# A change to a kernel

A Trainium2 kernel in raw Bass. Each change is traced through the code before it is run; then its result is given, and at the end why.

## The reference

~~~python
import numpy as np
import jax
import jax.numpy as jnp
def _softmax(x, axis=-1):
    return jax.nn.softmax(x, axis=axis)
def _gelu(x):
    return jax.nn.gelu(x, approximate=True)
def _silu(x):
    return jax.nn.silu(x)
def _sigmoid(x):
    return jax.nn.sigmoid(x)
def _layernorm(x, axis=-1, eps=1e-05):
    m = jnp.mean(x, axis=axis, keepdims=True)
    v = jnp.var(x, axis=axis, keepdims=True)
    return (x - m) / jnp.sqrt(v + eps)
def _scatter_add(tgt, idx, src, axis=0):
    return tgt.at[idx].add(src)
def _segment_sum(src, seg, n):
    return jax.ops.segment_sum(src, seg, n)
kernel_name = 'mk_adj_preln_d1_adj_r2_99074b'
def setup_inputs(seed: int=0):
    np.random.seed(seed)
    _w = jnp.asarray
    def _rec_inputs():
        import jax
        import jax.numpy as jnp
        _gk = jax.random.key(seed)
        x = -0.0005207 + 1.001 * jax.random.normal(jax.random.fold_in(_gk, 1), (4096, 256), jnp.float32)
        _a = jax.random.bernoulli(jax.random.fold_in(_gk, 2), 0.000488281, (4096, 4096))
        _a = jnp.logical_or(_a, jnp.swapaxes(_a, -1, -2))
        _a = jnp.logical_or(_a, jnp.eye(4096, dtype=bool))
        _af = _a.astype(jnp.float32)
        _af = _af * jax.random.uniform(jax.random.fold_in(_gk, 3), (4096, 4096), jnp.float32, 0.05, 5.41998)
        adj = _af
        return (x, adj)
    x, adj = _rec_inputs()
    def _L0_gnn_setup():
        import jax, jax.numpy as jnp
        import numpy as np
        N = 2048
        DIM_IN = 256
        DIM_Q = 256
        DIM_K = 256
        N_GRAPHS = 32
        key = jax.random.key(seed)
        ks = jax.random.split(key, 9)
        x = jax.random.normal(ks[0], (N, DIM_IN), dtype=jnp.float32)
        b = jax.random.normal(ks[1], (N, N), dtype=jnp.float32)
        edge_encoding = jax.random.normal(ks[2], (N, N), dtype=jnp.float32)
        ptr = jnp.arange(N_GRAPHS + 1, dtype=jnp.int64) * (N // N_GRAPHS)
        s_in = 1.0 / np.sqrt(DIM_IN)
        Wq = jax.random.normal(ks[3], (DIM_Q, DIM_IN), dtype=jnp.float32) * s_in
        bq = jnp.zeros((DIM_Q,), dtype=jnp.float32)
        Wk = jax.random.normal(ks[4], (DIM_K, DIM_IN), dtype=jnp.float32) * s_in
        bk = jnp.zeros((DIM_K,), dtype=jnp.float32)
        Wv = jax.random.normal(ks[5], (DIM_K, DIM_IN), dtype=jnp.float32) * s_in
        bv = jnp.zeros((DIM_K,), dtype=jnp.float32)
        return {'x': x, 'b': b, 'edge_encoding': edge_encoding, 'ptr': ptr, 'Wq': Wq, 'bq': bq, 'Wk': Wk, 'bk': bk, 'Wv': Wv, 'bv': bv}
    _L0_gnn_all = _L0_gnn_setup()
    _L0_gnn_in = {k: v for k, v in _L0_gnn_all.items() if k in ('ptr', 'Wq', 'bq', 'Wk', 'bk', 'Wv', 'bv')}
    del _L0_gnn_all
    return {'x': x, 'adj': adj, 'L0_gnn_ptr': _L0_gnn_in['ptr'], 'L0_gnn_Wq': _L0_gnn_in['Wq'], 'L0_gnn_bq': _L0_gnn_in['bq'], 'L0_gnn_Wk': _L0_gnn_in['Wk'], 'L0_gnn_bk': _L0_gnn_in['bk'], 'L0_gnn_Wv': _L0_gnn_in['Wv'], 'L0_gnn_bv': _L0_gnn_in['bv']}
def reference(x, adj, L0_gnn_ptr, L0_gnn_Wq, L0_gnn_bq, L0_gnn_Wk, L0_gnn_bk, L0_gnn_Wv, L0_gnn_bv):
    import jax
    import jax.numpy as jnp
    def _L0_gnn_ref(x, b, edge_encoding, ptr, Wq, bq, Wk, bk, Wv, bv):
        import jax, jax.numpy as jnp
        import numpy as np
        N = 2048
        DIM_IN = 256
        DIM_Q = 256
        DIM_K = 256
        N_GRAPHS = 32
        n = x.shape[0]
        graph_id = jnp.searchsorted(ptr, jnp.arange(n), side='right') - 1
        mask = graph_id[:, None] == graph_id[None, :]
        query = x @ Wq.T + bq
        key = x @ Wk.T + bk
        value = x @ Wv.T + bv
        scale = 1.0 / jnp.sqrt(jnp.float32(query.shape[-1]))
        a = jnp.where(mask, query @ key.T * scale, 0.0)
        scores = (a + b + edge_encoding) * jnp.where(mask, 1.0, -1000000.0)
        softmax = jax.nn.softmax(scores, axis=-1) * mask
        return softmax @ value
    h = jnp.maximum(_layernorm(x, axis=-1), 0.0)
    x = x + _L0_gnn_ref(h, adj, adj, L0_gnn_ptr, L0_gnn_Wq, L0_gnn_bq, L0_gnn_Wk, L0_gnn_bk, L0_gnn_Wv, L0_gnn_bv)
    return x
_drawn_inputs = setup_inputs
def setup_inputs(seed=0):
    import zlib
    import numpy as np
    out = dict(_drawn_inputs(seed))
    spreads = {'L0_gnn_bq': (0.0, 0.8), 'L0_gnn_bk': (0.0, 0.8), 'L0_gnn_bv': (0.0, 0.1)}
    factors = {}
    for name, (base, spread) in spreads.items():
        noise = np.random.default_rng([zlib.crc32(name.encode()), seed]).standard_normal(out[name].shape)
        drawn = base * np.exp(spread * noise) if base else spread * noise
        out[name] = jnp.asarray(drawn.astype(out[name].dtype))
    for name, factor in factors.items():
        out[name] = (out[name] * factor).astype(out[name].dtype)
    return out
~~~

## The kernel

This version passes the check below. Parts that the changes do not touch are left out, as marked.

~~~python
from contextlib import ExitStack
import concourse.bass as bass
from concourse import mybir
P = 128
BIG = 3.0e38
FAR = 1.0e30
FARTHEST = 1.5e38
OFF_SCALE = 2.0e6
EPS = 1e-5
ALU = mybir.AluOpType
ACT = mybir.ActivationFunctionType
AX = mybir.AxisListType
# ... lines 13 to 15 left out
def build_program(nc, x, adj, ptr, Wq, bq, Wk, bk, Wv, bv, out):
    N, D = x.shape
    H = N // 2
    NT = H // P
    NG = ptr.shape[0]
    GS = H // (ptr.shape[0] - 1)
    KD = D // P
    CH = 512
    NC = H // CH
# ... lines 25 to 27 left out
    DU = D + 1
    SC = 1.0 / float(D) ** 0.5
    with ExitStack() as ctx:
        def sb(name, shape, dt=F32, to=ctx):
            return to.enter_context(nc.sbuf_tensor(name, shape, dt))
        def ps(name):
            return ctx.enter_context(nc.psum_tensor(name, [P, 512], F32))
        def sem(name):
            return ctx.enter_context(nc.semaphore(name))
        def sem2(name):
            return [sem(name + "0"), sem(name + "1")]
        score_bank = [ps(f"score_bank{i}") for i in range(3)]
        turn_bank = [ps(f"turn_bank{i}") for i in range(2)]
# ... lines 41 to 47 stand in the diff
        WvT = sb("WvT", [P, KD, DU])
        bias_row = sb("bias_row", [P, DU])
        c_col = sb("c_col", [P, KD])
        c_wide = sb("c_wide", [P, KD, P])
        ident = sb("ident", [P, P])
        cap = sb("cap", [P, P])
        floor = sb("floor", [P, P])
        bq_col = sb("bq_col", [P, KD])
        bk_col = sb("bk_col", [P, KD])
        half = sb("half", [P, 1])
# ... lines 58 to 67 stand in the diff
        path = sb("path", [P, 1], I32)
        moments = sb("moments", [P, 2, 6])
# ... lines 70 to 72 left out
        xn = sb("xn", [P, 2, D])
        hT = sb("hT", [P, 2, KD, P])
        V32 = sb("V32", [P, 2, DU])
        Qs = sb("Qs", [P, 2, KD, P])
        out_s = sb("out_s", [P, 2, D])
        with ExitStack() as regular:
            adj_big = [sb(f"adj_big{i}", [P, N], to=regular) for i in range(2)]
            adj_small = [sb(f"adj_small{i}", [P, N], to=regular) for i in range(2)]
            hT_hi = sb("hT_hi", [P, KD, H], F32R, to=regular)
            hT_lo = sb("hT_lo", [P, KD, H], F32R, to=regular)
            V_hi = sb("V_hi", [P, NT, D], F32R, to=regular)
            V_lo = sb("V_lo", [P, NT, D], F32R, to=regular)
            u_big = sb("u_big", [P, NT], to=regular)
            PT32 = sb("PT32", [P, 2, CH], to=regular)
            PT_hi = sb("PT_hi", [P, NC, CH], F32R, to=regular)
            PT_lo = sb("PT_lo", [P, NC, CH], F32R, to=regular)
            G_hi = sb("G_hi", [P, KD, D], F32R, to=regular)
            G_lo = sb("G_lo", [P, KD, D], F32R, to=regular)
# ... lines 91 to 98 left out
            sum_s = sb("sum_s", [P, 2, 5], to=regular)
            sum_b = sb("sum_b", [P, 2, 5], to=regular)
# ... lines 101 to 107 stand in the diff
            g_V = sb("g_V", [P, N // P, DU], to=general)
            g_graph = sb("g_graph", [P, N], to=general)
# ... lines 110 to 114 left out
            g_ptr = sb("g_ptr", [P, NG], to=general)
            g_row = sb("g_row", [P, 3], to=general)
# ... lines 117 to 123 stand in the diff
        path_known = sem("path_known")
        w_wide = sem("w_wide")
        const_ready = sem("const_ready")
        ident_ready = sem("ident_ready")
        prep_psum = sem("prep_psum")
        prep_done = sem("prep_done")
        c_done = sem("c_done")
        c_spread = sem("c_spread")
        G_psum = sem("G_psum")
        G_step = sem("G_step")
        g_clear = sem("g_clear")
        moments_done = sem2("moments_done")
        mean_done = sem2("mean_done")
# ... lines 137 to 153 stand in the diff
        adj_s_in = sem2("adj_s_in")
        x_s_in = sem2("x_s_in")
# ... lines 156 to 188 left out
        b_probs = sem2("b_probs")
        b_tpsum = sem2("b_tpsum")
# ... lines 191 to 196 stand in the diff
        b_stored = sem2("b_stored")
        g_ids = sem("g_ids")
        g_graphs = sem("g_graphs")
        g_adj_in = sem("g_adj_in")
        g_step = sem("g_step")
        g_exp = sem("g_exp")
        g_spsum = sem("g_spsum")
        g_tpsum = sem("g_tpsum")
        g_turned = sem("g_turned")
        g_opsum = sem("g_opsum")
        g_out = sem("g_out")
# ... lines 208 to 215 stand in the diff
            eng.wait_ge(path_known, 1)
            return eng.value_load(path[0:1, 0:1], min_val=0, max_val=1) == 1
        def fixed(eng, value):
            return value if isinstance(value, int) else eng.to_reg(value)
        def alternate(eng, count, body):
            last = count // 2 - 1
            body(0, 0, None, 0)
            with eng.Fori(0, last) as it:
                body(it, 1, it, it + 1)
                body(it + 1, 0, it, it + 1)
            body(last, 1, last, None)
        block = ctx.enter_context(nc.Block())
        @block.sync
        def _(sp):
            sp.dma_start(ptr_row[:], ptr.rearrange("(a d) -> a d", a=1).broadcast_to([P, NG])
                         ).then_inc(ptr_in, 16)
            for w, dst in ((Wq, Wq_sb), (Wk, Wk_sb), (Wv, Wv_sb)):
                sp.dma_start(dst, w.rearrange("(c p) d -> p c d", p=P)).then_inc(w_in, 16)
            sp.dma_start(bq_col[:], bq.rearrange("(c p) -> p c", p=P),
                         allow_slow_non_contiguous=True).then_inc(w_in, 16)
            sp.dma_start(bk_col[:], bk.rearrange("(c p) -> p c", p=P),
# ... lines 237 to 245 stand in the diff
                    n = u * 2 + q
                    sp.wait_ge(adj_s_free[q], u + 1)
                    sp.dma_start(adj_small[q][:], adj[bass.ds(n * P, P), :]).then_inc(adj_s_in[q], 16)
                    sp.wait_ge(s_out[q], u + 1)
                    sp.dma_start(x_small[:, q, :], x[bass.ds(n * P, P), :]).then_inc(x_s_in[q], 16)
                    sp.wait_ge(adj_b_free[q], u + 1)
                    sp.dma_start(adj_big[q][:], adj[bass.ds(n * P + H, P), :]).then_inc(adj_b_in[q], 16)
                with sp.Fori(0, NT // 2) as u:
                    load(u, 0)
                    load(u, 1)
            with sp.Else():
                def g_rows_of(a, t):
                    return a[bass.ds(t * P, P), :]
                sp.dma_start(x_small[:, 0, :], g_rows_of(x, 0)).then_inc(x_s_in[0], 16)
                with sp.Fori(1, GT) as t:
                    sp.wait_ge(xn_ready[0], t)
                    sp.dma_start(x_small[:, 0, :], g_rows_of(x, t)).then_inc(x_s_in[0], 16)
                sp.wait_ge(g_graphs, 1)
                sp.dma_start(g_adj[:], g_rows_of(adj, 0)).then_inc(g_adj_in, 16)
                sp.dma_start(x_small[:, 1, :], g_rows_of(x, 0)).then_inc(g_x_in, 16)
                with sp.Fori(1, GT) as t:
                    sp.wait_ge(g_out, t)
                    sp.dma_start(g_rows_of(out, t - 1), out_s[:, 0, :]).then_inc(g_stored, 16)
                    sp.wait_ge(g_stored, t * 16)
                    sp.dma_start(g_adj[:], g_rows_of(adj, t)).then_inc(g_adj_in, 16)
                    sp.dma_start(x_small[:, 1, :], g_rows_of(x, t)).then_inc(g_x_in, 16)
                sp.wait_ge(g_out, GT)
                sp.dma_start(g_rows_of(out, GT - 1), out_s[:, 0, :]).then_inc(g_stored, 16)
                sp.wait_ge(g_stored, GT * 16)
        @block.scalar
        def _(act):
# ... lines 277 to 290 stand in the diff
                    act.activation(hT_hi[:, :, bass.ds((u * 2 + q) * 2 * P, 2 * P)],
                                   src.rearrange("p (c d) -> p c d", c=KD), ACT.Relu
                                   ).then_inc(p_hi[q], 1)
# ... lines 294 to 304 stand in the diff
                    act.wait_ge(b_qpsum[q], u + 1)
                    for c in range(KD):
                        last = act.activation(Qb32[:, c, :], m1[:, c * P:(c + 1) * P], ACT.Identity,
                                              bias=c_col[:, c:c + 1])
                    last.then_inc(b_q32[q], 1)
                q_big(0, 0)
                def turn_in_small(u, q):
                    act.wait_ge(s_turned[q], u + 1)
                    act.activation(hT[:, q].rearrange("p c d -> p (c d)"), m1[:, 0:D], ACT.Relu
# ... lines 314 to 320 left out
                def exp_big(q, i):
                    act.activation(probs[:, i * H // 2:(i + 1) * H // 2],
                                   adj_big[q][:, H + i * H // 2:H + (i + 1) * H // 2], ACT.Exp,
                                   bias=bound_b[:, q, 5:6], scale=-1.0,
                                   accum_out=sum_b[:, q, i:i + 1]).then_inc(b_probs[q], 1)
                def body(u, q, up, un):
                    act.wait_ge(s_stat[q], u + 1)
                    act.activation(diag[:, q, :], diag[:, q, :], ACT.Exp, bias=bound_s[:, q, 1:2],
                                   scale=-1.0, accum_out=sum_s[:, q, 0:1]).then_inc(s_probs[q], 1)
# ... lines 330 to 333 left out
                    act.copy(PsT[:, q, :], m1[:, 0:P]).then_inc(s_pT[q], 1)
# ... lines 335 to 340 left out
                    for c in range(NC):
                        act.wait_ge(b_tpsum[q], u * NC + (c + 1))
                        if up is not None:
                            act.wait_ge(b_pv[1 - q], up * NC + (c + 1))
# ... lines 345 to 347 left out
                        elif up is not None:
                            act.wait_ge(b_pT[1 - q], up * NC + (c + 3))
                        act.copy(PT32[:, c % 2, :], turn_bank[c % 2][:]).then_inc(b_pT32[q], 1)
                    act.activation(adj_big[q][:, 0:H], adj_big[q][:, 0:H], ACT.Exp,
                                   bias=bound_b[:, q, 6:7], scale=-1.0,
# ... lines 353 to 355 left out
                def store(u, q):
                    act.wait_ge(s_out[q], u + 2)
                    act.dma_start(out[bass.ds((u * 2 + q) * P, P), :], out_s[:, q, :]
                                  ).then_inc(s_stored[q], 16)
                    act.wait_ge(b_out[q], u + 2)
                    act.dma_start(out[bass.ds((u * 2 + q) * P + H, P), :], out_b[:, q, :]
                                  ).then_inc(b_stored[q], 16)
                alternate(act, NT, body)
                store(LAST, 1)
                for q in range(2):
# ... lines 366 to 371 stand in the diff
                    act.activation(g_hT[:, :, bass.ds(t * P, P)],
                                   m0[:, 0:D].rearrange("p (c d) -> p c d", c=KD), ACT.Relu
                                   ).then_inc(s_hT[0], 1)
                with act.Fori(0, GT) as t:
                    act.wait_ge(g_step, t * G_STEPS + G_BOUND)
                    for c in range(GC):
                        a = g_z[:, c * CH:(c + 1) * CH]
                        last = act.activation(a, a, ACT.Exp, bias=g_row[:, 2:3], scale=-1.0,
# ... lines 380 to 384 left out
                                 ).then_inc(g_turned, 1)
# ... lines 386 to 392 stand in the diff
                               pattern=[[-1, P]], channel_multiplier=1).then_inc(ident_ready, 1)
            pool.memset(half[:], -0.5).then_inc(ident_ready, 1)
# ... lines 395 to 397 left out
            def root(count, q):
                pool.wait_ge(var_ready[q], count)
# ... lines 400 to 417 stand in the diff
                    pool.wait_ge(b_q32[q], tiles)
                    pool.tensor_scalar(Qb_hi[:, q], Qb32[:], 1.0, 0.0, ALU.mult, ALU.add
                                       ).then_inc(b_qhi[q], 1)
                    pool.wait_ge(b_qhi[q], u + 1)
                    pool.tensor_tensor(Qb_lo[:, q], Qb32[:], Qb_hi[:, q].bitcast(F32), ALU.subtract
                                       ).then_inc(b_q[q], 1)
# ... lines 424 to 431 stand in the diff
                                           ALU.subtract).then_inc(b_pT[q], 1)
                alternate(pool, NT, body)
            with pool.Else():
# ... lines 435 to 437 left out
                with pool.Fori(0, GT) as t:
                    root(t + 1, 0)
# ... lines 440 to 447 stand in the diff
                dve.sem_inc(b_stored[q], 16)
# ... lines 449 to 453 left out
            dve.memset(cap[:], -FAR).then_inc(const_ready, 1)
            dve.memset(floor[:], -BIG).then_inc(const_ready, 1)
            dve.wait_ge(const_ready, 2)
            for g in range(P // GS):
                s = slice(g * GS, (g + 1) * GS)
                dve.memset(cap[s, s], BIG)
                last = dve.memset(floor[s, s], FAR)
            last.then_inc(const_ready, 1)
            dve.wait_ge(const_ready, 3)
            dve.wait_ge(w_in, 6 * 16)
            for c in range(KD):
# ... lines 465 to 493 stand in the diff
                dve.wait_ge(const_ready, 3)
                dve.wait_ge(moments_done[q], count)
                dve.bn_aggr(mean_var[:, q, :], moments[:, q, :]).then_inc(mean_done[q], 1)
                dve.wait_ge(mean_done[q], count)
                dve.tensor_scalar(var_eps[:, q:q + 1], mean_var[:, q, 1:2], EPS, None, ALU.add
                                  ).then_inc(var_ready[q], 1)
            def normalize(src, count, q):
                dve.wait_ge(rstd_ready[q], count)
# ... lines 502 to 540 stand in the diff
                                      ALU.min, accum_out=bound_b[:, q, 0:1]).then_inc(b_off[q], 1)
# ... lines 542 to 548 stand in the diff
                    before = fixed(dve, u + 1 if c == 0 else u * NC + c)
                    dve.wait_ge(const_ready, 3)
                    dve.wait_ge(b_spsum[q], products)
                    dve.wait_ge(b_offu[q] if c == 0 else b_scores[q], before)
                    a = adj_big[q][:, H + c * CH:H + (c + 1) * CH]
                    dve.tensor_tensor_reduce(a, score_bank[c % 3][:], a, -2.0, bound_b[:, q, 1 + c:2 + c],
                                             ALU.add, ALU.min, bound_b[:, q, 2 + c:3 + c]
                                             ).then_inc(b_scores[q], 1)
                def out_big(u, q):
                    dve.wait_ge(adj_b_free[q], u + 2)
                    dve.tensor_reduce(sum_b[:, q, 3:4], sum_b[:, q, 0:3], AX.X, ALU.add
                                      ).then_inc(b_total[q], 1)
                    dve.wait_ge(b_total[q], u + 1)
# ... lines 562 to 567 stand in the diff
                                             op0=ALU.mult, op1=ALU.add).then_inc(b_out[q], 1)
                def off_small(u, q, i):
                    a = adj_small[q][:, i * H:(i + 1) * H]
                    dve.tensor_scalar(a, a, OFF_SCALE, None, ALU.mult, ALU.min,
                                      accum_out=off_min[:, q, i:i + 1]).then_inc(s_off[q], 1)
                def mask_small(u, q):
                    block_cols = adj_small[q][:, bass.ds((u * 2 + q) * P, P)]
                    dve.wait_ge(adj_s_in[q], u * 16 + 16)
                    dve.tensor_tensor(diag[:, q, :], block_cols, cap[:], ALU.min).then_inc(s_diag[q], 1)
# ... lines 577 to 580 left out
                def out_small(u, q):
# ... lines 582 to 588 left out
                    dve.wait_ge(x_s_in[q], u * 16 + 16)
# ... lines 590 to 594 left out
                def body(u, q, up, un):
# ... lines 596 to 600 left out
                    dve.tensor_tensor(V32[:, q, :], m0[:, 0:DU], bias_row[:], ALU.add).then_inc(s_v[q], 1)
# ... lines 602 to 605 left out
                    dve.scalar_tensor_tensor(out=bound_s[:, q, 0:1], in0=off_min[:, q, 0:1],
                                             scalar=off_min[:, q, 1:2], in1=V32[:, q, D:DU],
                                             op0=ALU.min, op1=ALU.add).then_inc(s_offu[q], 1)
                    tiles = fixed(dve, u + 1)
                    dve.wait_ge(const_ready, 3)
                    dve.wait_ge(s_offu[q], tiles)
                    dve.wait_ge(s_spsum[q], tiles)
                    dve.tensor_tensor_reduce(diag[:, q, :], m0[:, 0:P], diag[:, q, :], -2.0,
                                             bound_s[:, q, 0:1], ALU.add, ALU.min, bound_s[:, q, 1:2]
                                             ).then_inc(s_bound[q], 1)
                    dve.wait_ge(s_bound[q], u + 1)
                    dve.tensor_tensor(bound_s[:, q, 2:3], bound_s[:, q, 1:2], V32[:, q, D:DU],
# ... lines 618 to 624 stand in the diff
                    dve.tensor_tensor(bound_b[:, q, 6:7], bound_b[:, q, 5:6],
# ... lines 626 to 632 stand in the diff
                        mask_small(un, 1 - q)
                    if up is not None:
                        out_big(up, 1 - q)
# ... lines 636 to 641 stand in the diff
                dve.memset(g_rows[:], 0.0).then_inc(g_clear, 1)
                dve.wait_ge(g_clear, 1)
                with dve.Fori(0, NG) as i:
                    edge = g_ptr[:, bass.ds(i, 1)]
                    dve.scalar_tensor_tensor(out=g_graph[:], in0=g_key_id, scalar=edge, in1=g_graph[:],
                                             op0=ALU.is_ge, op1=ALU.add)
                    dve.scalar_tensor_tensor(out=g_rows[:], in0=g_row_id[:], scalar=edge,
                                             in1=g_rows[:], op0=ALU.is_ge, op1=ALU.add
                                             ).then_inc(g_clear, 1)
                    dve.wait_ge(g_clear, i + 2)
                with dve.Fori(0, GT) as t:
                    dve.wait_ge(x_s_in[0], t * 16 + 16)
# ... lines 654 to 659 left out
                dve.sem_inc(g_graphs, 1)
                with dve.Fori(0, GT) as t:
# ... lines 662 to 700 left out
                    dve.sem_inc(g_out, 1)
        @block.tensor
        def _(pe):
            pe.wait_ge(w_in, 6 * 16)
            pe.wait_ge(ident_ready, 2)
            for i in range(KD):
                for o in range(KD):
                    last = pe.transpose(m1[:, i * D + o * P:i * D + (o + 1) * P],
# ... lines 709 to 729 stand in the diff
                                        ident[:])
                last.then_inc(done[q], 1)
            def project_v(bank, q, done):
                for c in range(KD):
                    last = pe.matmul(bank[:, 0:DU], hT[:, q, c, :], WvT[:, c, :], start=(c == 0),
                                     stop=(c == KD - 1))
# ... lines 736 to 742 stand in the diff
                            last = pe.transpose(score_bank[q][:, (c * 2 + i) * P:(c * 2 + i + 1) * P],
                                                xn_two[q][:, i, c * P:(c + 1) * P], ident[:])
                    last.then_inc(p_turned[q], 1)
# ... lines 746 to 752 stand in the diff
                            last = pe.matmul(V_two_bank[q][i][:, 0:DU],
# ... lines 754 to 759 stand in the diff
                    for j in range(KD):
                        k = 0
                        for c in range(KD):
                            for g, h in ((G_hi, hT_hi), (G_hi, hT_lo), (G_lo, hT_hi)):
                                last = pe.matmul(m1[:, j * P:(j + 1) * P], g[:, c, j * P:(j + 1) * P],
                                                 h[:, c, bass.ds((u * 2 + q) * P, P)], start=(k == 0),
                                                 stop=(k == 3 * KD - 1))
# ... lines 767 to 778 stand in the diff
                    k = 0
                    for j in range(KD):
                        for a, h in ((Qb_hi, hT_hi), (Qb_hi, hT_lo), (Qb_lo, hT_hi)):
                            last = pe.matmul(score_bank[c % 3][:], a[:, q, j, :],
# ... lines 783 to 803 left out
                pe.wait_ge(xn_ready[0], 1)
                turn(m1, 0, s_turned)
                def body(u, q, up, un):
# ... lines 807 to 812 left out
                    if up is not None:
                        pe.wait_ge(s_out[1 - q], up + 2)
                    project_v(m0, q, s_vpsum)
                    pe.wait_ge(b_q[q], u + 1)
                    if up is not None:
                        pe.wait_ge(b_scores[1 - q], up * NC + NC)
# ... lines 819 to 831 left out
                    if un is not None:
                        pe.wait_ge(b_q32[1 - q], un + 1)
                    pe.transpose(m1[:, 0:P], diag[:, q, :], ident[:]).then_inc(s_tpsum[q], 1)
# ... lines 835 to 842 left out
                    if un is not None:
                        pe.wait_ge(xn_ready[1 - q], un + 1)
                        turn(m1, 1 - q, s_turned)
                    for c in range(NC):
                        turn_probs(u, q, c)
                        if c == 1 and up is not None:
                            attend(up, 1 - q, 2)
                            attend(up, 1 - q, 3)
                alternate(pe, NT, body)
                pe.wait_ge(b_out[0], LAST + 2)
# ... lines 853 to 858 stand in the diff
                    turn(m0, 0, s_turned)
                    pe.wait_ge(s_hT[0], t + 1)
                    project_v(m1, 0, s_vpsum)
                    pe.wait_ge(s_v[0], t + 1)
                with pe.Fori(0, GT) as t:
                    for j in range(KD):
                        for c in range(KD):
                            last = pe.matmul(m1[:, j * P:(j + 1) * P], G32[:, c, j * P:(j + 1) * P],
                                             g_hT[:, c, bass.ds(t * P, P)], start=(c == 0),
# ... lines 868 to 910 left out
~~~

## The check

Each version is built for the chip and then run in the instruction-level simulator with its race detector on. The run must end, and the outputs must be finite and agree with the reference within bounds. A version can fail by a data race, a semaphore race, a deadlock, NaN or inf, wrong values, a read of memory that it has not written, or a refusal by the build. The simulator fills memory that was never written with NaN and refuses most reads of bytes that still belong to an earlier tile.

## Change 1, to the kernel above

~~~diff
--- before.py
+++ after.py
@@ -41,7 +41,7 @@
         out_bank = ps("out_bank")
         m0 = ps("m0")
         m1 = ps("m1")
-        x_big = sb("x_big", [P, NT + 1, D])
+        x_big = sb("x_big", [P, NT, D])
         x_small = sb("x_small", [P, 2, D])
         probs = sb("probs", [P, H])
         G32 = sb("G32", [P, KD, D])
@@ -58,10 +58,10 @@
         W_sb = probs[:, 0:3 * KD * D].rearrange("p (w c d) -> p w c d", w=3, c=KD)
         Wq_sb, Wk_sb, Wv_sb = W_sb[:, 0], W_sb[:, 1], W_sb[:, 2]
         bq_wide = probs[:, 3 * KD * D:3 * KD * D + KD * P].rearrange("p (c d) -> p c d", c=KD)
-        all_moments = sb("all_moments", [P, NT + 1, 6])
-        all_mean_var = sb("all_mean_var", [P, NT + 1, 2])
-        all_var_eps = sb("all_var_eps", [P, NT + 1])
-        all_rstd = sb("all_rstd", [P, NT + 1])
+        moments_two = sb("moments_two", [P, 2, 2, 6])
+        mean_var_two = sb("mean_var_two", [P, 2, 2, 2])
+        var_eps_two = sb("var_eps_two", [P, 2, 2])
+        rstd_two = sb("rstd_two", [P, 2, 2])
         ptr_row = sb("ptr_row", [P, NG], I32)
         ptr_drawn = sb("ptr_drawn", [P, NG], I32)
         ptr_same = sb("ptr_same", [P, NG])
@@ -101,7 +101,6 @@
             out_b = sb("out_b", [P, 2, D], to=regular)
             xn_two = [xn[:], PT32[:, 0, :].rearrange("p (i d) -> p i d", i=2)]
             hT_two = [hT[:].rearrange("p a b q -> p (a b q)"), out_b[:].rearrange("p i d -> p (i d)")]
-            V_two = [V32[:], probs[:, 0:2 * DU].rearrange("p (i d) -> p i d", i=2)]
             V_two_bank = [turn_bank, [out_bank, score_bank[2]]]
         with ExitStack() as general:
             g_hT = sb("g_hT", [P, KD, N], to=general)
@@ -117,7 +116,7 @@
             g_sum = sb("g_sum", [P, GC + 2], to=general)
             g_key_id = g_z[:].bitcast(I32)
         w_in = sem("w_in")
-        x_in = [sem(f"x_in{i}") for i in range(5)]
+        x_in = [sem("x_in_first"), sem("x_in_rest")]
         ptr_in = sem("ptr_in")
         ptr_id = sem("ptr_id")
         ptr_step = sem("ptr_step")
@@ -137,17 +136,16 @@
         var_ready = sem2("var_ready")
         rstd_ready = sem2("rstd_ready")
         xn_ready = sem2("xn_ready")
-        p_moments = sem("p_moments")
-        p_mean = sem("p_mean")
-        p_var = sem("p_var")
-        p_rstd = sem("p_rstd")
+        p_moments = sem2("p_moments")
+        p_mean = sem2("p_mean")
+        p_var = sem2("p_var")
+        p_rstd = sem2("p_rstd")
         p_xn = sem2("p_xn")
         p_turned = sem2("p_turned")
         p_h32 = sem2("p_h32")
         p_hi = sem2("p_hi")
         p_lo = sem2("p_lo")
         p_vpsum = sem2("p_vpsum")
-        p_v32 = sem2("p_v32")
         p_vhi = sem2("p_vhi")
         p_vlo = sem2("p_vlo")
         adj_b_in = sem2("adj_b_in")
@@ -191,6 +189,7 @@
         b_pT32 = sem2("b_pT32")
         b_pT = sem2("b_pT")
         b_pv = sem2("b_pv")
+        b_base = sem2("b_base")
         b_total = sem2("b_total")
         b_recip = sem2("b_recip")
         b_out = sem2("b_out")
@@ -208,8 +207,8 @@
         g_stored = sem("g_stored")
         g_x_in = sem("g_x_in")
         LAST = NT // 2 - 1
-        Q4 = NT // 4
-        LOTS = [(i * Q4, (i + 1) * Q4) for i in range(4)] + [(NT, NT + 1)]
+        TWO = NT // 4
+        FIRST = 4
         G_BOUND = GC + 9
         G_STEPS = G_BOUND + 5
         def regular_ptr(eng):
@@ -237,9 +236,8 @@
                          allow_slow_non_contiguous=True).then_inc(w_in, 16)
             sp.dma_start(bias_row[:, 0:D], bv.rearrange("(a d) -> a d", a=1).broadcast_to([P, D])
                          ).then_inc(w_in, 16)
-            for i, (a, b) in enumerate(LOTS):
-                rows = x[H + a * P:H + b * P, :] if a < NT else x[0:P, :]
-                sp.dma_start(x_big[:, a:b, :], rows.rearrange("(t p) d -> p t d", p=P)
+            for i, (a, b) in enumerate(((0, FIRST), (FIRST, NT))):
+                sp.dma_start(x_big[:, a:b, :], x[H + a * P:H + b * P, :].rearrange("(t p) d -> p t d", p=P)
                              ).then_inc(x_in[i], 16)
             with sp.If(regular_ptr(sp)):
                 def load(u, q):
@@ -277,14 +275,23 @@
             for q in range(2):
                 act.sem_inc(adj_s_free[q], 1)
                 act.sem_inc(adj_b_free[q], 1)
+                act.sem_inc(p_hi[q], 1)
             act.wait_ge(prep_psum, 1)
             act.activation(WvT[:, :, 0:D], m1[:, 0:KD * D].rearrange("p (c d) -> p c d", c=KD),
                            ACT.Copy).then_inc(prep_done, 1)
-            act.wait_ge(G_psum, 1)
-            act.activation(G32[:].rearrange("p c d -> p (c d)"), m0[:, 0:KD * D], ACT.Copy,
-                           scale=SC / 2).then_inc(G_step, 1)
+            def take_G():
+                act.wait_ge(G_psum, 2)
+                act.activation(c_col[:], m1[:, 0:KD], ACT.Copy, scale=SC / 2).then_inc(c_done, 1)
+                act.activation(G32[:].rearrange("p c d -> p (c d)"), m0[:, 0:KD * D], ACT.Copy,
+                               scale=SC / 2).then_inc(G_step, 1)
+                act.wait_ge(c_done, 1)
+                for c in range(KD):
+                    last = act.activation(c_wide[:, c, :], ident[:], ACT.Identity,
+                                          bias=c_col[:, c:c + 1], scale=0.0)
+                last.then_inc(c_spread, 1)
             with act.If(regular_ptr(act)):
                 def turn_in(u, q):
+                    act.wait_ge(p_lo[q], u + 1)
                     act.wait_ge(p_turned[q], u + 1)
                     src = score_bank[q][:]
                     act.activation(hT_two[q], src, ACT.Relu).then_inc(p_h32[q], 1)
@@ -294,11 +301,18 @@
                 def before(u, q, up, un):
                     if un is not None:
                         turn_in(un, 1 - q)
-                    tiles = fixed(act, u + 2)
+                    twos = fixed(act, u + 1)
                     act.wait_ge(prep_done, 2)
-                    act.wait_ge(p_v32[q], tiles)
-                    act.activation(V_hi[:, bass.ds((u * 2 + q) * 2, 2), :], V_two[q][:, :, 0:D],
-                                   ACT.Copy).then_inc(p_vhi[q], 1)
+                    act.wait_ge(p_vpsum[q], twos)
+                    for i in range(2):
+                        last = act.activation(V_hi[:, bass.ds((u * 2 + q) * 2 + i, 1), :],
+                                              V_two_bank[q][i][:, 0:D].rearrange("p (i d) -> p i d", i=1),
+                                              ACT.Copy)
+                    last.then_inc(p_vhi[q], 1)
+                    if up is None:
+                        take_G()
+                        act.activation(G_hi[:].rearrange("p c d -> p (c d)"), m0[:, 0:KD * D], ACT.Copy,
+                                       scale=SC / 2).then_inc(G_step, 1)
                 turn_in(0, 0)
                 alternate(act, NT // 2, before)
                 def q_big(u, q):
@@ -366,6 +380,7 @@
                     act.wait_ge(s_stored[q], 16 * (NT // 2 + 1))
                     act.wait_ge(b_stored[q], 16 * (NT // 2 + 1))
             with act.Else():
+                take_G()
                 with act.Fori(0, GT) as t:
                     act.wait_ge(s_turned[0], t + 1)
                     act.activation(hT[:, 0].rearrange("p c d -> p (c d)"), m0[:, 0:D], ACT.Relu)
@@ -386,7 +401,7 @@
         @block.gpsimd
         def _(pool):
             for q in range(2):
-                pool.sem_inc(p_vlo[q], 1)
+                pool.sem_inc(p_lo[q], 1)
             pool.memset(ident[:], 0.0).then_inc(ident_ready, 1)
             pool.wait_ge(ident_ready, 1)
             pool.affine_select(out=ident[:], in_=ident[:], compare_op=ALU.not_equal, fill=1.0, base=0,
@@ -400,18 +415,31 @@
                 pool.tensor_tensor(rstd[:, q:q + 1], var_eps[:, q:q + 1], half[:, 0:1], ALU.pow
                                    ).then_inc(rstd_ready[q], 1)
             with pool.If(regular_ptr(pool)):
-                for i, (a, b) in enumerate(LOTS):
-                    pool.wait_ge(p_var, i + 1)
-                    pool.tensor_tensor(all_rstd[:, a:b], all_var_eps[:, a:b],
-                                       half[:, 0:1].broadcast_to([P, b - a]), ALU.pow
-                                       ).then_inc(p_rstd, 1)
-                def before(u, q, up, un):
-                    at = bass.ds((u * 2 + q) * 2, 2)
-                    pool.wait_ge(p_vhi[q], u + 1)
-                    pool.tensor_tensor(V_lo[:, at, :], V_two[q][:, :, 0:D],
-                                       V_hi[:, at, :].bitcast(F32), ALU.subtract)
-                    pool.tensor_copy(u_big[:, at], V_two[q][:, :, D]).then_inc(p_vlo[q], 1)
-                alternate(pool, NT // 2, before)
+                def root_two(u, q):
+                    pool.wait_ge(p_var[q], u + 1)
+                    pool.tensor_tensor(rstd_two[:, q, :], var_eps_two[:, q, :],
+                                       half[:, 0:1].broadcast_to([P, 2]), ALU.pow
+                                       ).then_inc(p_rstd[q], 1)
+                def split_two(u, q):
+                    at = bass.ds((u * 2 + q) * 2 * P, 2 * P)
+                    pool.wait_ge(p_hi[q], u + 2)
+                    pool.tensor_tensor(hT_lo[:, :, at], hT_two[q].rearrange("p (c d) -> p c d", c=KD),
+                                       hT_hi[:, :, at].bitcast(F32), ALU.subtract).then_inc(p_lo[q], 1)
+                for u in range(2):
+                    root_two(u, 0)
+                    root_two(u, 1)
+                with pool.Fori(0, TWO - 2) as u:
+                    for q in range(2):
+                        split_two(u, q)
+                        root_two(u + 2, q)
+                pool.wait_ge(G_step, 2)
+                pool.tensor_tensor(G_lo[:], G32[:], G_hi[:].bitcast(F32), ALU.subtract
+                                   ).then_inc(G_step, 1)
+                split_two(TWO - 2, 0)
+                split_two(TWO - 2, 1)
+                root(1, 0)
+                split_two(TWO - 1, 0)
+                split_two(TWO - 1, 1)
                 def q_split(u, q):
                     tiles = fixed(pool, u + 1)
                     pool.wait_ge(ident_ready, 3)
@@ -424,8 +452,11 @@
                 q_split(0, 0)
                 def body(u, q, up, un):
                     if un is not None:
-                        root(un + (1 - q), 1 - q)
+                        root(un + 1, 1 - q)
                         q_split(un, 1 - q)
+                    row = x_big[:, bass.ds(u * 2 + q, 1), :]
+                    pool.tensor_tensor(row, row, bias_row[:, 0:D].rearrange("p (i d) -> p i d", i=1),
+                                       ALU.add).then_inc(b_base[q], 1)
                     for c in range(NC):
                         pool.wait_ge(b_pT32[q], u * NC + (c + 1))
                         pool.tensor_tensor(PT_lo[:, c, :], PT32[:, c % 2, :], PT_hi[:, c, :].bitcast(F32),
@@ -440,8 +471,7 @@
         @block.vector
         def _(dve):
             for q in range(2):
-                dve.sem_inc(p_lo[q], 1)
-                dve.sem_inc(p_v32[q], 1)
+                dve.sem_inc(p_vlo[q], 1)
                 dve.sem_inc(s_out[q], 1)
                 dve.sem_inc(b_out[q], 1)
                 dve.sem_inc(s_stored[q], 16)
@@ -465,29 +495,11 @@
                 last = dve.tensor_scalar(bq_wide[:, c, :], cap[:], 0.0, bq_col[:, c:c + 1], ALU.mult,
                                          ALU.add)
             last.then_inc(w_wide, 1)
-            for i, (a, b) in enumerate(LOTS):
-                dve.wait_ge(x_in[i], 16)
-                for t in range(a, b):
-                    last = dve.bn_stats(all_moments[:, t, :], x_big[:, t, :])
-                last.then_inc(p_moments, 1)
-                dve.wait_ge(p_moments, i + 1)
-                for t in range(a, b):
-                    last = dve.bn_aggr(all_mean_var[:, t, :], all_moments[:, t, :])
-                last.then_inc(p_mean, 1)
-                dve.wait_ge(p_mean, i + 1)
-                dve.tensor_scalar(all_var_eps[:, a:b], all_mean_var[:, a:b, 1], EPS, None, ALU.add
-                                  ).then_inc(p_var, 1)
-            dve.wait_ge(prep_psum, 2)
-            dve.tensor_scalar(c_col[:], out_bank[:, 0:KD], SC / 2, None, ALU.mult).then_inc(c_done, 1)
-            dve.tensor_scalar(WvT[:, :, D], out_bank[:, KD:2 * KD], SC, None, ALU.mult)
-            dve.tensor_scalar(bias_row[:, D:DU], out_bank[:, 2 * KD:2 * KD + 1], SC, None, ALU.mult
-                              ).then_inc(prep_done, 1)
-            dve.wait_ge(c_done, 1)
-            for c in range(KD):
-                last = dve.tensor_scalar(c_wide[:, c, :], cap[:], 0.0, c_col[:, c:c + 1], ALU.mult,
-                                         ALU.add)
-            last.then_inc(c_spread, 1)
-            dve.wait_ge(c_spread, 1)
+            def take_u():
+                dve.wait_ge(prep_psum, 2)
+                dve.tensor_scalar(WvT[:, :, D], out_bank[:, 0:KD], SC, None, ALU.mult)
+                dve.tensor_scalar(bias_row[:, D:DU], out_bank[:, KD:KD + 1], SC, None, ALU.mult
+                                  ).then_inc(prep_done, 1)
             def statistics(src, count, q):
                 dve.bn_stats(moments[:, q, :], src).then_inc(moments_done[q], 1)
                 count = fixed(dve, count)
@@ -502,39 +514,63 @@
                 dve.tensor_scalar(xn[:, q, :], src, mean_var[:, q, 0:1], rstd[:, q:q + 1],
                                   ALU.subtract, ALU.mult).then_inc(xn_ready[q], 1)
             with dve.If(regular_ptr(dve)):
-                def normalize_big(u, q):
+                def stat_two(u, q):
+                    for i in range(2):
+                        last = dve.bn_stats(moments_two[:, q, i, :],
+                                            x_big[:, bass.ds((u * 2 + q) * 2 + i, 1), :])
+                    last.then_inc(p_moments[q], 1)
+                    twos = fixed(dve, u + 1)
+                    dve.wait_ge(const_ready, 3)
+                    dve.wait_ge(p_moments[q], twos)
+                    for i in range(2):
+                        last = dve.bn_aggr(mean_var_two[:, q, i, :], moments_two[:, q, i, :])
+                    last.then_inc(p_mean[q], 1)
+                    dve.wait_ge(p_mean[q], twos)
+                    dve.tensor_scalar(var_eps_two[:, q, :], mean_var_two[:, q, :, 1], EPS, None, ALU.add
+                                      ).then_inc(p_var[q], 1)
+                def normalize_two(u, q):
+                    dve.wait_ge(p_rstd[q], u + 1)
                     for i in range(2):
                         n = (u * 2 + q) * 2 + i
                         last = dve.tensor_scalar(xn_two[q][:, i, :], x_big[:, n, :],
-                                                 all_mean_var[:, n, 0:1], all_rstd[:, bass.ds(n, 1)],
+                                                 mean_var_two[:, q, i, 0:1], rstd_two[:, q, i:i + 1],
                                                  ALU.subtract, ALU.mult)
                     last.then_inc(p_xn[q], 1)
-                dve.wait_ge(p_rstd, len(LOTS))
-                normalize_big(0, 0)
-                dve.wait_ge(G_step, 1)
-                dve.tensor_copy(G_hi[:], G32[:]).then_inc(G_step, 1)
-                dve.wait_ge(G_step, 2)
-                dve.tensor_tensor(G_lo[:], G32[:], G_hi[:].bitcast(F32), ALU.subtract
-                                  ).then_inc(G_step, 1)
-                def before(u, q, up, un):
-                    if un is not None:
-                        normalize_big(un, 1 - q)
-                    dve.wait_ge(p_hi[q], u + 1)
-                    at = bass.ds((u * 2 + q) * 2 * P, 2 * P)
-                    dve.scalar_tensor_tensor(out=hT_lo[:, :, at],
-                                             in0=score_bank[q][:].rearrange("p (c d) -> p c d", c=KD),
-                                             scalar=0.0, in1=hT_hi[:, :, at].bitcast(F32),
-                                             op0=ALU.max, op1=ALU.subtract).then_inc(p_lo[q], 1)
-                    dve.wait_ge(p_vlo[q], u + 1)
-                    dve.wait_ge(p_vpsum[q], u + 1)
+                def split_v(u, q):
+                    n = (u * 2 + q) * 2
+                    dve.wait_ge(p_vhi[q], u + 1)
                     for i in range(2):
-                        last = dve.tensor_tensor(V_two[q][:, i, :], V_two_bank[q][i][:, 0:DU],
-                                                 bias_row[:], ALU.add)
-                    last.then_inc(p_v32[q], 1)
-                alternate(dve, NT // 2, before)
-                dve.tensor_scalar(xn[:, 0, :], x_big[:, NT, :], all_mean_var[:, NT, 0:1],
-                                  all_rstd[:, NT:NT + 1], ALU.subtract, ALU.mult
-                                  ).then_inc(xn_ready[0], 1)
+                        dve.tensor_tensor(u_big[:, bass.ds(n + i, 1)], V_two_bank[q][i][:, D:DU],
+                                          bias_row[:, D:DU], ALU.add)
+                        last = dve.tensor_tensor(V_lo[:, n + i, :], V_two_bank[q][i][:, 0:D],
+                                                 V_hi[:, n + i, :].bitcast(F32), ALU.subtract)
+                    last.then_inc(p_vlo[q], 1)
+                dve.wait_ge(x_in[0], 16)
+                stat_two(0, 0)
+                stat_two(0, 1)
+                take_u()
+                normalize_two(0, 0)
+                normalize_two(0, 1)
+                dve.wait_ge(x_in[1], 16)
+                stat_two(1, 0)
+                stat_two(1, 1)
+                with dve.Fori(0, TWO - 2) as u:
+                    for q in range(2):
+                        dve.wait_ge(p_turned[q], u + 1)
+                        normalize_two(u + 1, q)
+                        split_v(u, q)
+                        stat_two(u + 2, q)
+                for q in range(2):
+                    dve.wait_ge(p_turned[q], TWO - 1)
+                    normalize_two(TWO - 1, q)
+                    split_v(TWO - 2, q)
+                dve.wait_ge(x_s_in[0], 16)
+                statistics(x_small[:, 0, :], 1, 0)
+                split_v(TWO - 1, 0)
+                dve.wait_ge(p_turned[0], TWO)
+                normalize(x_small[:, 0, :], 1, 0)
+                split_v(TWO - 1, 1)
+                dve.wait_ge(c_spread, 1)
                 def off_big(u, q):
                     dve.wait_ge(adj_b_in[q], u * 16 + 16)
                     dve.tensor_scalar(adj_big[q][:, 0:H], adj_big[q][:, 0:H], OFF_SCALE, None, ALU.mult,
@@ -542,7 +578,7 @@
                     dve.wait_ge(b_off[q], u + 1)
                     dve.tensor_tensor(bound_b[:, q, 1:2], bound_b[:, q, 0:1],
                                       u_big[:, bass.ds(u * 2 + q, 1)], ALU.add).then_inc(b_offu[q], 1)
-                dve.wait_ge(p_vlo[1], NT // 4 + 1)
+                dve.wait_ge(p_vlo[1], TWO + 1)
                 off_big(0, 0)
                 def scores(u, q, c):
                     products = fixed(dve, u * NC + (c + 1))
@@ -562,6 +598,7 @@
                     dve.reciprocal(sum_b[:, q, 4:5], sum_b[:, q, 3:4]).then_inc(b_recip[q], 1)
                     dve.wait_ge(b_recip[q], u + 1)
                     dve.wait_ge(b_stored[q], u * 16 + 16)
+                    dve.wait_ge(b_base[q], u + 1)
                     dve.wait_ge(b_pv[q], u * NC + NC)
                     dve.scalar_tensor_tensor(out=out_b[:, q, :], in0=out_bank[:, 0:D],
                                              scalar=sum_b[:, q, 4:5], in1=x_big[:, u * 2 + q, :],
@@ -618,7 +655,7 @@
                                       ALU.subtract).then_inc(s_stat[q], 1)
                     if un is not None:
                         dve.wait_ge(x_s_in[1 - q], un * 16 + 16)
-                        statistics(x_small[:, 1 - q, :], un + (1 - q), 1 - q)
+                        statistics(x_small[:, 1 - q, :], un + 1, 1 - q)
                     scores(u, q, 2)
                     scores(u, q, 3)
                     dve.wait_ge(b_scores[q], u * NC + NC)
@@ -626,7 +663,7 @@
                                       u_big[:, bass.ds(u * 2 + q, 1)], ALU.subtract
                                       ).then_inc(b_stat[q], 1)
                     if un is not None:
-                        normalize(x_small[:, 1 - q, :], un + (1 - q), 1 - q)
+                        normalize(x_small[:, 1 - q, :], un + 1, 1 - q)
                         off_big(un, 1 - q)
                     out_small(u, q)
                     if un is not None:
@@ -636,6 +673,8 @@
                 alternate(dve, NT, body)
                 out_big(LAST, 1)
             with dve.Else():
+                take_u()
+                dve.wait_ge(c_spread, 1)
                 dve.wait_ge(g_ids, 2)
                 dve.tensor_copy(g_ptr[:], ptr_row[:])
                 dve.memset(g_graph[:], 0.0)
@@ -709,21 +748,25 @@
                                         Wv_sb[:, o, i * P:(i + 1) * P], ident[:])
             last.then_inc(prep_psum, 1)
             pe.wait_ge(w_wide, 1)
-            for k, (w, b) in enumerate(((Wk_sb, bq_col), (Wq_sb, bk_col))):
+            def columns(bank, w, b):
                 for i in range(KD):
                     for o in range(KD):
-                        pe.matmul(out_bank[:, k * KD + i:k * KD + i + 1], w[:, o, i * P:(i + 1) * P],
-                                  b[:, o:o + 1], start=(o == 0), stop=(o == KD - 1))
+                        last = pe.matmul(bank[:, i:i + 1], w[:, o, i * P:(i + 1) * P], b[:, o:o + 1],
+                                         start=(o == 0), stop=(o == KD - 1))
+                return last
+            columns(out_bank, Wq_sb, bk_col)
             for o in range(KD):
-                last = pe.matmul(out_bank[:, 2 * KD:2 * KD + 1], bq_wide[:, o, :], bk_col[:, o:o + 1],
+                last = pe.matmul(out_bank[:, KD:KD + 1], bq_wide[:, o, :], bk_col[:, o:o + 1],
                                  start=(o == 0), stop=(o == KD - 1))
             last.then_inc(prep_psum, 1)
-            for i in range(KD):
-                for o in range(KD):
-                    last = pe.matmul(m0[:, i * D:(i + 1) * D], Wq_sb[:, o, i * P:(i + 1) * P],
-                                     Wk_sb[:, o, :], start=(o == 0), stop=(o == KD - 1))
-            last.then_inc(G_psum, 1)
-            pe.wait_ge(prep_done, 2)
+            def make_G():
+                pe.wait_ge(prep_done, 2)
+                columns(m1, Wk_sb, bq_col).then_inc(G_psum, 1)
+                for i in range(KD):
+                    for o in range(KD):
+                        last = pe.matmul(m0[:, i * D:(i + 1) * D], Wq_sb[:, o, i * P:(i + 1) * P],
+                                         Wk_sb[:, o, :], start=(o == 0), stop=(o == KD - 1))
+                last.then_inc(G_psum, 1)
             def turn(bank, q, done):
                 for c in range(KD):
                     last = pe.transpose(bank[:, c * P:(c + 1) * P], xn[:, q, c * P:(c + 1) * P],
@@ -736,7 +779,7 @@
                 last.then_inc(done[q], 1)
             with pe.If(regular_ptr(pe)):
                 def turn_big(u, q):
-                    pe.wait_ge(p_lo[q], u + 1)
+                    pe.wait_ge(p_hi[q], u + 1)
                     pe.wait_ge(p_xn[q], u + 1)
                     for c in range(KD):
                         for i in range(2):
@@ -746,7 +789,9 @@
                 def before(u, q, up, un):
                     if un is not None:
                         turn_big(un, 1 - q)
-                    pe.wait_ge(p_v32[q], u + 1)
+                    pe.wait_ge(p_vlo[q], u + 1)
+                    if up is None:
+                        pe.wait_ge(prep_done, 2)
                     pe.wait_ge(p_h32[q], u + 1)
                     for i in range(2):
                         for c in range(KD):
@@ -754,6 +799,8 @@
                                              hT_two[q][:, (c * 2 + i) * P:(c * 2 + i + 1) * P],
                                              WvT[:, c, :], start=(c == 0), stop=(c == KD - 1))
                     last.then_inc(p_vpsum[q], 1)
+                    if up is None:
+                        make_G()
                 turn_big(0, 0)
                 alternate(pe, NT // 2, before)
                 def q_big(u, q):
@@ -767,12 +814,12 @@
                                 k += 1
                     last.then_inc(b_qpsum[q], 1)
                 pe.wait_ge(G_step, 3)
-                pe.wait_ge(p_lo[0], NT // 4 + 1)
-                pe.wait_ge(p_lo[1], NT // 4 + 1)
+                pe.wait_ge(p_lo[0], TWO + 1)
+                pe.wait_ge(p_lo[1], TWO + 1)
                 q_big(0, 0)
                 pe.wait_ge(b_q32[0], 1)
-                pe.wait_ge(p_vlo[0], NT // 4 + 1)
-                pe.wait_ge(p_vlo[1], NT // 4 + 1)
+                pe.wait_ge(p_vlo[0], TWO + 1)
+                pe.wait_ge(p_vlo[1], TWO + 1)
                 def score_chunk(u, q, c):
                     if c == 3:
                         pe.wait_ge(b_scores[q], u * NC + 1)
@@ -853,6 +900,7 @@
                 for c in range(NC):
                     attend(LAST, 1, c)
             with pe.Else():
+                make_G()
                 pe.wait_ge(G_step, 1)
                 with pe.Fori(0, GT) as t:
                     pe.wait_ge(xn_ready[0], t + 1)
~~~

### Trace

1. Hunks in order, with N=4096, D=256, H=2048, NT=16, KD=2, CH=512, NC=4, DU=257, GS=64:
   - `x_big` loses one slot.
   - The `all_*` statistics become `moments_two`, `mean_var_two`, `var_eps_two`, `rstd_two`.
   - `V_two` is dropped.
   - `x_in` goes from five to two; `p_moments`/`p_mean`/`p_var`/`p_rstd` become pairs; `p_v32` goes; `b_base` is new; TWO=4, FIRST=4.
   - sync loads tiles 0-3, then 4-15.
   - scalar seeds `p_hi`, gains `take_G` (`c_col`, `G32`, `c_wide`), takes `V_hi` straight from PSUM, writes `G_hi`.
   - gpsimd seeds `p_lo`, gains `root_two`, `split_two`, `G_lo`, and adds `bias_row` into `x_big` under `b_base`.
   - vector seeds `p_vlo`, gains `take_u`, `stat_two`, `normalize_two`, `split_v`; `out_big` waits `b_base`; counts become `un + 1`.
   - tensor gains `columns` and `make_G`, with waits moved to `p_hi` and `p_vlo`.

2. Bounds of loads. `stat_two(0,0)` and `(0,1)` read tiles 0-3 after `x_in[0]`; `stat_two(1,0)` reads tile 4 after `x_in[1]`. The top index is (3*2+1)*2+1=15, which fits NT=16. The lost slot NT held x rows 0-127; they now come from `x_small[:, 0, :]` after `x_s_in[0]` reaches 16, and the load needs only the seeded `s_out[0]`.

3. Do the statistics pairs get overwritten early? `root_two(1,q)` overwrites `rstd_two` after `p_var[q]>=2`, which vector raises only after `normalize_two(0,q)`. `stat_two(1,q)` overwrites `var_eps_two` after `normalize_two` waited `p_rstd[q]>=1`. In the loop `normalize_two(u + 1, q)` precedes `stat_two(u + 2, q)`, so the same order holds at u=0 and u=1. `xn_two[q]` is rewritten after `p_turned[q]>=u+1`, and the last `normalize` into `xn[:, 0, :]` waits `p_turned[0]>=4`, the total.

4. Can the engines wait in a ring? First trip: `turn_big(0,0)` and `(0,1)` pass on seeded `p_hi=1`. Scalar's `turn_in(0,0)` and `(0,1)` pass on seeded `p_lo=1` and raise `p_hi` to 2. PE's V product needs `prep_done` 2, which `take_u` and the `WvT` copy give. `make_G` is issued before PE's next body, so `take_G` gets `G_psum` 2. `split_v(0,0)` then gets `p_vhi[0]=1` and `stat_two(2,0)` follows.
   Middle trip: gpsimd `split_two(1,0)` needs `p_hi[0]>=3`, from `turn_in(1,0)`, which needs `p_lo[0]>=2` from `split_two(0,0)`. `root_two(3,0)` needs `p_var[0]>=4`, after `split_v(1,0)`, after scalar's `before(1,0)`, which needs `p_lo[1]>=2` from `split_two(0,1)`, already issued.

5. Last trip: `root(1, 0)` stands between `split_two(2,1)` and `split_two(3,0)`. Vector's `statistics` comes after `split_v(2,1)`, which needs scalar `before(2,1)` with `turn_in(3,0)` and `p_lo[0]>=4`; `split_two(2,0)` gives 1+3=4. `split_v(3,0)` needs `turn_in(3,1)` and `p_lo[1]>=4`, also given before `root`. Final `p_lo` and `p_vlo` are 5, the `TWO + 1` that PE waits for. No ring appears.

6. PSUM reuse. `score_bank[q]` is rewritten by `turn_big` after `p_hi[q]>=u+1`, raised after scalar's second read. gpsimd now reads `hT_two`, not the bank, which respects the Trainium skill's PSUM page: GpSimd cannot touch PSUM. `V_two_bank[q]` is read by scalar, then by vector after `p_vhi`, and rewritten after `p_vlo[q]>=u+1`. `out_bank` is read by `take_u` before `prep_done` 2, which the first V product awaits. Does `make_G` hit m1 while `WvT` is copied from it? `pe.wait_ge(prep_done, 2)` orders that.

7. `hT_two[q]` is rewritten by `turn_in(u,q)` after `p_lo[q]` (gpsimd's read) and after scalar's own earlier `p_vpsum[q]` wait (PE's read). `probs` held the weights; its next writer, `exp_big`, comes long after `G_psum`.

8. Same-engine reads. `split_v` reads `bias_row[:, D:DU]` from `take_u`; the vector page of the Trainium skill says the pipeline drain does not make such a read safe. The chain `prep_done` → V product → `p_vpsum` → `p_vhi` carries the wait. `c_col` to `c_wide` has `act.wait_ge(c_done, 1)`. `G_lo` waits `G_step` 2, and PE waits 3, which follows `c_wide` too.

9. Counts: `root(un + 1, 1 - q)` and `statistics(..., un + 1, 1 - q)`: tile 0 now counts on q=0, so tile un on either parity is increment un+1. PE already waits `xn_ready[1 - q]` for `un + 1`. These agree.

10. `b_base`: gpsimd adds `bias_row[:, 0:D]` to slot u*2+q once, and `out_big` waits `b_base[q]>=u+1`. Earlier readers of the row ended before `var_ready[1]`, which `root(1, 1)` awaits. Ordering holds. `bn_stats` on a `[P,1,D]` view is a form the Trainium skill does not describe; no printed line refuses it.

11. What does the move of bv do to the value? Before, `V_two` was bank plus `bias_row`, so `V_hi`+`V_lo` held V with bv. Now `V_hi` is the bank alone and `V_lo` is bank minus `V_hi`: bv is absent. The output becomes (Σp·V)/total + x + bv. That equals the reference only if the in-mask weights sum to 1.

12. Do they? The reference has `softmax(scores) * mask`, with no renormalising. Rows 2048-4095 all have graph id 32, so their mask is columns 2048-4095. For the other 2048 columns the score is 2·adj·(-1e6), and adj is zero in about 99.9% of them, so the score is 0, not a large negative. The kernel follows: `off_big` scales `adj_big[q][:, 0:H]` by 2e6, exp runs over it with `bound_b[:, q, 6:7]`, and the total reduces `sum_b[:, q, 0:3]`, of which `exp_big` fills columns 0 and 1. The accumulator line of the off exp is left out, but the reference alone settles the requirement.

13. Size. Off-mask mass is about 2048·exp(0). On-mask mass is about 2048·exp(a) with a of order 1, plus a diagonal term exp(2·adj) with 2·adj between 0.1 and 10.84. Where the diagonal is moderate, off-mask weight is some tenths of the total. The correct bias is bv·(on fraction), so the error is bv·(off fraction); bv has deviation 0.1, giving several hundredths on outputs of order 1, over most of 2048 rows. The hi/lo splitting throughout suggests far finer agreement is sought. The small rows keep bv inside `V32`, so they are unaffected.

14. Weighing: orders, counts and aliases closed; the unlisted risk is the 3-D `bn_stats` view. The bias fault is certain on every schedule and gives finite numbers. The forecast is a run that ends with wrong values in the second half of the output.

Verdict before the run: it gives wrong values (chance of passing: 8 in 100).

### Result

The version gave wrong values.

~~~text
output 0 (4096, 256): relative error 2.286e-02 (under 2e-2 is asked for); farthest at (2686, 29): 0.7162786722183228 for 0.9501100182533264
~~~

## Trying a fix

Steps 11 to 13 found this fault. Row 2686 lies in the half that `out_big` writes; the pair 0.7163 and 0.9501 differs by 0.2338, and 2.286e-02 exceeds 2e-2. The repair must weight bv by in-mask probabilities, so it belongs inside V.

~~~diff
--- before.py
+++ after.py
@@ -190,5 +190,4 @@
         b_pT = sem2("b_pT")
         b_pv = sem2("b_pv")
-        b_base = sem2("b_base")
         b_total = sem2("b_total")
         b_recip = sem2("b_recip")
@@ -455,7 +454,4 @@
                         root(un + 1, 1 - q)
                         q_split(un, 1 - q)
-                    row = x_big[:, bass.ds(u * 2 + q, 1), :]
-                    pool.tensor_tensor(row, row, bias_row[:, 0:D].rearrange("p (i d) -> p i d", i=1),
-                                       ALU.add).then_inc(b_base[q], 1)
                     for c in range(NC):
                         pool.wait_ge(b_pT32[q], u * NC + (c + 1))
@@ -541,6 +537,5 @@
                     dve.wait_ge(p_vhi[q], u + 1)
                     for i in range(2):
-                        dve.tensor_tensor(u_big[:, bass.ds(n + i, 1)], V_two_bank[q][i][:, D:DU],
-                                          bias_row[:, D:DU], ALU.add)
+                        dve.tensor_copy(u_big[:, bass.ds(n + i, 1)], V_two_bank[q][i][:, D:DU])
                         last = dve.tensor_tensor(V_lo[:, n + i, :], V_two_bank[q][i][:, 0:D],
                                                  V_hi[:, n + i, :].bitcast(F32), ALU.subtract)
@@ -599,5 +594,4 @@
                     dve.wait_ge(b_recip[q], u + 1)
                     dve.wait_ge(b_stored[q], u * 16 + 16)
-                    dve.wait_ge(b_base[q], u + 1)
                     dve.wait_ge(b_pv[q], u * NC + NC)
                     dve.scalar_tensor_tensor(out=out_b[:, q, :], in0=out_bank[:, 0:D],
@@ -795,8 +789,9 @@
                     pe.wait_ge(p_h32[q], u + 1)
                     for i in range(2):
+                        pe.matmul(V_two_bank[q][i][:, 0:DU], ident[:], bias_row[:], start=True, stop=False)
                         for c in range(KD):
                             last = pe.matmul(V_two_bank[q][i][:, 0:DU],
                                              hT_two[q][:, (c * 2 + i) * P:(c * 2 + i + 1) * P],
-                                             WvT[:, c, :], start=(c == 0), stop=(c == KD - 1))
+                                             WvT[:, c, :], start=False, stop=(c == KD - 1))
                     last.then_inc(p_vpsum[q], 1)
                     if up is None:
~~~

The product of `ident` and `bias_row` seeds each V bank with both biases, so `V_hi` plus `V_lo` holds bv, and `u_big` takes a copy without adding its bias twice. `prep_done` at 2 and `w_in` already order the reads of `bias_row`. With the addition to `x_big` gone, `b_base` has no use. The accumulation group gains one opening matmul, and counts on remaining semaphores stand. The risk is small: a race rule about the new reader. Chance of passing: 88 in 100.

The patched version passed the check.

The run confirms that bv carried inside V brings the output within bounds, with the added bank product and without `b_base`; it tested no hunk alone, and the patched version was not run on a chip. The patch cures the fault. It gives up gpsimd's addition into `x_big` and adds a product for every V bank. `out_big` was another place to mend: scale `bias_row` by the in-mask share of the total.

## Why change 1 failed

The rule comes from the reference: `softmax(scores) * mask` is not renormalised, so bv has to be scaled by the in-mask share of the softmax. Before the change `V_two` held the bank plus `bias_row`, so the probabilities weighted bv together with V; change 1 takes it out of V and adds it in full to `x_big`. The error is plain arithmetic, present on every schedule, so a chip would give the same wrong values (not run).

The trace in hindsight. Step 11 found the missing bv and step 12 decided the case from the reference, with the off-mask accumulator line unseen. Step 7 is false: "its next writer, `exp_big`, comes long after `G_psum`"; `bq_wide` lies in `probs` and vector writes it before `G_psum`, but in columns 1536 to 1791, past the weights in columns 0 to 1535, so the conclusion stands. Step 2 is false where it says that the load "needs only the seeded `s_out[0]`": `load` first waits for `adj_s_free[q]`, which scalar seeds too, so nothing blocks. The final counts recompute: `p_lo` and `p_vlo` end at 1+4=5, and x tiles reach index 15. Step 13 estimated the size from the input distributions; its inference that far finer agreement is sought was wrong, since the bound is 2e-2 and the error exceeded it only narrowly. The `bn_stats` view doubted in step 10 built and ran, and the patched version passed with it unchanged.

To carry over. When an additive bias is moved past a weighted average, check in the reference that the weights applied sum to one; a softmax masked afterwards without renormalising does not allow it.
